# A change to a kernel

A Trainium2 kernel in raw Bass. Each change is traced through the code before it is run; then its result is given, and at the end why.

## The inputs

From the reference program:

~~~python
kernel_name = 'mk_macaron_d1_jaxref_r8_ac37a9'
_drawn_inputs = setup_inputs
def setup_inputs(seed: int=0):
    np.random.seed(seed)
    _w = jnp.asarray
    def _L0_attn_setup():
        import jax, jax.numpy as jnp
        import numpy as np
        D_MODEL = 128
        NUM_HEADS = 16
        D_K = D_MODEL // NUM_HEADS
        BATCH, SEQ = (2, 256)
        key = jax.random.key(seed)
        k = jax.random.split(key, 5)
        std = np.sqrt(2.0 / (D_MODEL + D_MODEL)).astype(np.float32)
        return {'x': jax.random.normal(k[0], (BATCH, SEQ, D_MODEL), dtype=jnp.float32), 'WQ': jax.random.normal(k[1], (D_MODEL, D_MODEL), dtype=jnp.float32) * std, 'WK': jax.random.normal(k[2], (D_MODEL, D_MODEL), dtype=jnp.float32) * std, 'WV': jax.random.normal(k[3], (D_MODEL, D_MODEL), dtype=jnp.float32) * std, 'WO': jax.random.normal(k[4], (D_MODEL, D_MODEL), dtype=jnp.float32) * std}
    _L0_attn_in = _L0_attn_setup()
    def _L0_ffn_setup():
        import jax, jax.numpy as jnp
        import numpy as np
        B, T, D, H, E, TOPK = (2, 256, 128, 256, 8, 2)
        key = jax.random.key(seed)
        ks = jax.random.split(key, 5)
        s_in = 1.0 / np.sqrt(D)
        s_hid = 1.0 / np.sqrt(H)
        return {'x': jax.random.normal(ks[0], (B, T, D), dtype=jnp.float32), 'gate_w': jax.random.normal(ks[1], (E, D), dtype=jnp.float32) * s_in, 'w1': jax.random.normal(ks[2], (E, H, D), dtype=jnp.float32) * s_in, 'w2': jax.random.normal(ks[3], (E, D, H), dtype=jnp.float32) * s_hid, 'w3': jax.random.normal(ks[4], (E, H, D), dtype=jnp.float32) * s_in}
    _L0_ffn_in = _L0_ffn_setup()
    _d = {'L0_attn_x': _L0_attn_in['x'], 'L0_attn_WQ': _L0_attn_in['WQ'], 'L0_attn_WK': _L0_attn_in['WK'], 'L0_attn_WV': _L0_attn_in['WV'], 'L0_attn_WO': _L0_attn_in['WO'], 'L0_ffn_gate_w': _L0_ffn_in['gate_w'], 'L0_ffn_w1': _L0_ffn_in['w1'], 'L0_ffn_w2': _L0_ffn_in['w2'], 'L0_ffn_w3': _L0_ffn_in['w3']}
    _x0 = _d['L0_attn_x']
    _d['L0_attn_x'] = jax.random.normal(jax.random.fold_in(jax.random.key(seed), 1), (16, 256, 128), dtype=_x0.dtype)
    del _x0
    return _d
def setup_inputs(seed=0):
    import zlib
    import numpy as np
    out = dict(_drawn_inputs(seed))
    spreads = {}
    factors = {}
    for name, (base, spread) in spreads.items():
        noise = np.random.default_rng([zlib.crc32(name.encode()), seed]).standard_normal(out[name].shape)
        drawn = base * np.exp(spread * noise) if base else spread * noise
        out[name] = jnp.asarray(drawn.astype(out[name].dtype))
    for name, factor in factors.items():
        out[name] = (out[name] * factor).astype(out[name].dtype)
    return out
~~~

## The kernel

This version passes the check below. Parts that the changes do not touch are left out, as marked.

~~~python
from contextlib import ExitStack
import numpy as np
import concourse.bass as bass
from concourse import mybir
F32 = mybir.dt.float32
F16 = mybir.dt.float16
BF16 = mybir.dt.bfloat16
I32 = mybir.dt.int32
ALU = mybir.AluOpType
ACT = mybir.ActivationFunctionType
AX = mybir.AxisListType
P = 128
D = 128
SEQ = 256
HEADS, DK = 16, 8
E, HID = 8, 256
TILES = 4
GTOK = TILES * P
CHUNKS = E * HID // P
LAG = 3
HG = 4
PAIRS = 8
HALF = 64
WSCALE = 256.0
EPS = 1e-5
NEG = -1.0e30
MLIMIT = 60000.0
SM_SCALE = DK ** -0.5
# ... lines 29 to 38 stand in the diff
NTMAX = max(NT)
RTMAX = max(RT)
ETILES = RTMAX * P // SLOTS
Y_TILE = tuple(sum(NT[:s]) for s in range(SETS))
Y_SECOND = Y_TILE[SECOND]
Y_DENSE = (0, E * BLOCKS[0])
U_TILE = tuple(y + E * BLOCKS[0] for y in Y_TILE)
U_SECOND = U_TILE[SECOND]
# ... lines 47 to 52 left out
D_Y = 2
D_IO = 4
D_YG = 4
D_XT = 6
# ... lines 57 to 63 left out
def done(n, depth=0):
    return n + 1 + depth
def build_macaron(nc, x_in, w_up1, w_up3, w_down, w_small, out, batches):
    groups = batches * SEQ // GTOK
    assert groups == GROUPS and batches == 2 * GROUPS
    rows = [n * SLOTS for n in NT]
    sorted_x = [nc.dram_tensor(f"sorted_x{k}", (rows[k], 2 * D), F16, kind="Internal").ap() for k in range(SETS)]
    qk_rows = [nc.dram_tensor(f"qk_rows{k}", (P, 4, GTOK), F16, kind="Internal").ap() for k in range(2)]
    sorted_y = [nc.dram_tensor(f"sorted_y{k}", (rows[k], D), F32, kind="Internal").ap() for k in range(SETS)]
    ctx = ExitStack()
    with ctx:
        def sb(name, shape, dt):
            return ctx.enter_context(nc.sbuf_tensor(name, shape, dt))
        def sem(name):
            return ctx.enter_context(nc.semaphore(name))
        X = sb("X", [P, groups * TILES * D], F32)
# ... lines 80 to 101 left out
        before = sb("before", [P, E, E], F32)
        tile_no = sb("tile_no", [P, NTMAX, E - 1], F32)
        stats = sb("stats", [P, TILES, 6], F32)
        meanvar = sb("meanvar", [P, TILES, 2], F32)
        var_eps = sb("var_eps", [P, TILES], F32)
        minus_half = sb("minus_half", [P, TILES], F32)
        rstd = sb("rstd", [P, TILES], F32)
        xn = sb("xn", [P, TILES, D], F32)
# ... lines 110 to 112 left out
        r_meanvar = sb("r_meanvar", [P, GROUPS, TILES, 2], F32)
        r_var_eps = sb("r_var_eps", [P, GROUPS, TILES], F32)
        r_rstd = sb("r_rstd", [P, GROUPS, TILES], F32)
        r_shift = sb("r_shift", [P, GROUPS, TILES], F32)
        r_xn = sb("r_xn", [P, 2, TILES, D], F32)
# ... lines 118 to 141 left out
        zc = sb("zc", [P, 2, 2, PAIRS, GTOK], F16)
# ... lines 143 to 151 left out
        on = sb("on", [P, 2, D], F32)
# ... lines 153 to 192 left out
        consts = sem("consts")
# ... lines 194 to 196 left out
        rstd_done = sem("rstd_done")
        xn_done = sem("xn_done")
# ... lines 199 to 206 left out
        y_added = sem("y_added")
# ... lines 208 to 219 left out
        r_mean = sem("r_mean")
        r_eps_added = sem("r_eps_added")
        r_rstd_done = sem("r_rstd_done")
        r_shift_made = sem("r_shift_made")
        r_scaled = sem("r_scaled")
        r_xn_first = sem("r_xn_first")
        r_xn_done = sem("r_xn_done")
        xs_hi = sem("xs_hi")
        xs_lo = sem("xs_lo")
        gate_step = sem("gate_step")
        gate_diff = sem("gate_diff")
# ... lines 231 to 254 left out
        qk_stored = [sem("q_stored"), sem("k_stored")]
        zc_done = [sem("zc_done0"), sem("zc_done1")]
        vaug_set = sem("vaug_set")
        zc_set = sem("zc_set")
        out_done = sem("out_done")
        held = sem("held")
        def hold(eng, what, value):
            eng.wait_ge(what, value)
            eng.sem_inc(held, 1)
# ... lines 264 to 268 left out
        CONSTS = 22
# ... lines 270 to 277 left out
        def m0_use(g, which=0):
            if g < 2 or g == 2 and which < 3:
                return M0_ATT + 4 * g + which
            if g == groups - 1:
                return M0_ATT + (37, 38, 39, 42)[which]
            return M0_ATT + 6 * g - 6 + which + (2 if which == 3 else 0)
# ... lines 284 to 288 left out
        def x_place(s, i):
            k = Y_TILE[s] + i - (Y_SECOND if s >= SECOND else 0)
            ring, first = (xt_second, D_XT) if s >= SECOND else (xt_first, 0)
# ... lines 292 to 298 left out
        EARLY = 2 * TILES
# ... lines 300 to 322 left out
            return 4 * b - 1
        def max_use(b):
# ... lines 325 to 330 stand in the diff
            g = b // 2 - 2
            return g if b % 2 == 0 and 0 <= g < LATE else None
# ... lines 333 to 336 left out
        def _(sp):
            xv = x_in.rearrange("(t p) d -> p t d", p=P)
            Xv = X[:, :].rearrange("p (t d) -> p t d", d=D)
            for g in range(groups):
                sp.dma_start(Xv[:, g * TILES:(g + 1) * TILES, :], xv[:, g * TILES:(g + 1) * TILES, :])\
                    .then_inc(x_loaded[g], 16)
                if g == 0:
                    sp.dma_start(wsmall_f[:, :], w_small).then_inc(small_loaded, 16)
            def fill(k):
                sp.dma_start(sorted_x[k].rearrange("(t p) d -> p t d", p=P),
                             zeros[:, :].unsqueeze(1).broadcast_to([P, rows[k] // P, 2 * D])).then_inc(zeroed[k], 16)
            sp.wait_ge(consts, 1)
# ... lines 349 to 354 left out
            def blank_values():
                row_of = value_row[:, :, :].rearrange("p a b -> p (a b)")
                sp.dma_start(vaug[:, :, :, :, :].rearrange("p a b c d -> p (a b c d)").rearrange("p (n c) -> p n c", c=2 * D),
                             row_of.unsqueeze(1).broadcast_to([P, 16, 2 * D])).then_inc(vaug_set, 16)
            def blank_keys():
                sp.wait_ge(w_lo, 13)
                for par in range(2):
                    for side, what in ((0, zeros), (1, ones_h)):
                        sp.dma_start(zc[:, par, side].rearrange("p a b -> p (a b)").rearrange("p (n c) -> p n c", c=2 * D),
                                     what[:, :].unsqueeze(1).broadcast_to([P, 16, 2 * D])).then_inc(zc_set, 16)
            sp.wait_ge(consts, 18)
            blank_values()
            blank_keys()
            def load(s, i):
                x, loaded, _ = x_place(s, i)
                if tile_before(s, i) is not None:
                    sp.wait_ge(h3_ready, done(tile_before(s, i)))
                sp.dma_start_transpose(x, sorted_x[s][i * SLOTS:(i + 1) * SLOTS, :]).then_inc(loaded, 16)
            def store(s, i):
                y, _ = y_place(s, i)
                sp.wait_ge(y_copied, done(Y_TILE[s] + i, D_Y))
                sp.dma_start(sorted_y[s][i * SLOTS:(i + 1) * SLOTS, :].rearrange("(u p) d -> p u d", p=P), yb[:, y])\
                    .then_inc(y_stored[y], 16)
            def keep_products(g, par, which):
# ... lines 379 to 385 stand in the diff
                hold(sp, qk_stored[side], 16 * (g + 1))
                if not isinstance(g, int) or g > 1:
                    hold(sp, st_ready, done(PAIRS * (2 * g - 3) + 4 * half + 3))
                src = qk_rows[par].rearrange("(h i) c t -> i c h t", i=2 * DK)
                pairs = slice(4 * half, 4 * half + 4)
# ... lines 391 to 396 stand in the diff
                for a in range(2):
                    r = HALF * (a + 1) - 1
                    sp.dma_start(zc[r:r + 1, (q // 2) % 2, 0, :, e * SEQ:(e + 1) * SEQ],
# ... lines 400 to 417 left out
            def experts(tiles, beside=None, first_loads=lambda s, i: -D_XT):
                for k in range(-D_XT, len(tiles)):
                    for j, (s, i) in enumerate(tiles):
                        if max(j - D_XT, first_loads(s, i)) == k:
                            if i == 0:
                                sp.wait_ge(scattered[s], 16 * 2 * RT[s])
                            load(s, i)
                    if k >= LAG:
                        store(*tiles[k - LAG])
                    if beside:
                        beside(k)
# ... lines 429 to 452 stand in the diff
                    fill(b // 2 - 2)
            experts([(s, i) for s in (2, 3) for i in range(NT[s])])
            ov = out.rearrange("(t p) d -> p t d", p=P)
            def finished(t, n):
                sp.dma_start(ov[:, t:t + n, :], Xv[:, t:t + n, :]).then_inc(out_done, 16)
            def dense_finished(m):
                sp.wait_ge(y_added, done(Y_DENSE[1] + E * m + E - 1, D_Y))
                finished(D0[1] + 2 * m, 2)
            def routed_finished(s, t, n):
                sp.wait_ge(x_sum, 2 * (A_TILE[s] + t + n))
# ... lines 463 to 472 left out
            sp.wait_ge(out_done, 16 * 10)
        @block.gpsimd
        def _(pool):
            ps = nc.gpsimd
            ps.memset(zeros[:, :], 0.0).then_inc(consts, 1)
            ps.memset(minus_half[:, :], -0.5).then_inc(consts, 1)
            ps.memset(ident[:, :], 0.0).then_inc(consts, 1)
            pool.wait_ge(consts, 3)
            ps.affine_select(out=ident[:, :], in_=ident[:, :], compare_op=ALU.not_equal, fill=1.0, base=0,
                             pattern=[[-1, P]], channel_multiplier=1).then_inc(consts, 1)
            pool.wait_ge(consts, 4)
            ps.tensor_copy(ident_h[:, :], ident[:, :]).then_inc(consts, 1)
            ps.tensor_copy(ident_b[:, :], ident[:, :]).then_inc(consts, 1)
            def routing_constants():
                ps.iota(rank[:, :, :], pattern=[[0, ALL], [-1, E]], base=E, channel_multiplier=0,
                        allow_small_or_imprecise_dtypes=True).then_inc(consts, 1)
                ps.memset(ones_b[:, :], 1.0).then_inc(consts, 1)
                ps.memset(earlier[:, :], 1.0).then_inc(consts, 1)
                ps.memset(chosen[:, RTMAX, :], 0.0).then_inc(consts, 1)
                ps.memset(before[:, :, :], 1.0).then_inc(consts, 1)
                ps.iota(bounds[:, :, :], pattern=[[0, E], [SLOTS, ETILES]], base=0, channel_multiplier=0,
                        allow_small_or_imprecise_dtypes=True).then_inc(consts, 1)
# ... lines 495 to 514 left out
            def layer_norm(n):
                hold(pool, ln_mean, TILES * (n + 1))
                ps.tensor_scalar(var_eps[:, :], meanvar[:, :, 1], EPS, None, ALU.add).then_inc(eps_added, 1)
                pool.wait_ge(eps_added, done(n))
                ps.tensor_tensor(rstd[:, :], var_eps[:, :], minus_half[:, :], ALU.pow).then_inc(rstd_done, 1)
            def route_norm(s, g, buf):
# ... lines 521 to 527 left out
                pool.wait_ge(r_eps_added, done(n))
                ps.tensor_tensor(r_rstd[:, buf, :], r_var_eps[:, buf, :], minus_half[:, :], ALU.pow)\
                    .then_inc(r_rstd_done, 1)
                if s == 0:
                    pool.wait_ge(r_rstd_done, done(n))
# ... lines 533 to 543 left out
            def scatter(s, t, pace=None, ks=range(2)):
                if t == 0 and 0 in ks:
                    pool.wait_ge(rows_done, s + 1)
                    pool.wait_ge(xs_lo, GROUPS * (s // SECOND) + -(-(R0[s] + RT[s]) // TILES))
                    pool.wait_ge(zeroed[s], 16)
                for k in ks:
                    if pace is not None:
                        pace(2 * t + k)
                    ps.indirect_dma_start(
                        out=sorted_x[s],
                        out_offset=bass.IndirectOffsetOnAxis(ap=row[:, s, k, t:t + 1], axis=0),
                        in_=xs[:, R0[s] + t, :], in_offset=None).then_inc(scattered[s], 16)
            def gather(s, t, ks=range(2)):
# ... lines 557 to 562 left out
                for k in ks:
                    ps.indirect_dma_start(
                        out=yg[:, a % D_YG, k, :], out_offset=None, in_=sorted_y[s],
# ... lines 566 to 577 stand in the diff
                    pool.wait_ge(rstd_done, done(n))
                ps.tensor_scalar(xn[:, t, :], X[:, (TILES * n + t) * D:(TILES * n + t + 1) * D], meanvar[:, t, 0:1],
                                 rstd[:, t:t + 1], ALU.subtract, ALU.mult).then_inc(xn_done, 1)
# ... lines 581 to 590 stand in the diff
                                 negmax[:, q % 2].rearrange("p h a s -> p s (h a)")[:, 0:2, :],
                                 -MLIMIT, MLIMIT, ALU.max, ALU.min).then_inc(clamp_done, 1)
            def normalise_rows(g, buf, t):
                if t == 0:
                    pool.wait_ge(r_rstd_done, done(GROUPS + g))
                    pool.wait_ge(xs_lo, GROUPS + g)
                ps.tensor_scalar(r_xn[:, g % 2, t, :], X[:, (TILES * g + t) * D:(TILES * g + t + 1) * D],
                                 r_meanvar[:, buf, t, 0:1], r_rstd[:, buf, t:t + 1], ALU.subtract, ALU.mult)\
                    .then_inc(r_xn_done, 1)
            def step(b, q, G, scores=True, ln=True, gathers=(), route=None, scatters=(None, ())):
                first, moments = scatters
# ... lines 602 to 643 left out
            for d in range(2 * RT[3]):
                pool.wait_ge(hi_done, done(U_TILE[2] + LAG + 6 * d // 10, D_H))
# ... lines 646 to 650 left out
        def _(act):
# ... lines 652 to 654 left out
            act.sem_inc(y_copied, D_Y)
# ... lines 656 to 661 left out
            def x_high(use, par):
                act.wait_ge(m0_ready, done(use))
                s_.activation(xh[:, par, :], bank[:, B_M0, :], ACT.Copy).then_inc(m0_hi, 1)
            def normalise_first(g):
                act.wait_ge(r_scaled, g + 1)
                if g >= 2:
                    act.wait_ge(xs_lo, g - 1)
                for t in range(TILES):
                    s_.activation(r_xn[:, g % 2, t, :], X[:, (TILES * g + t) * D:(TILES * g + t + 1) * D], ACT.Identity,
                                  bias=r_shift[:, g, t:t + 1], scale=r_rstd[:, g, t:t + 1])\
                        .then_inc(r_xn_first, 1)
            def rows_high(s, g):
                if s == 0:
                    act.wait_ge(r_xn_first, TILES * (g + 1))
                else:
                    act.wait_ge(r_xn_done, TILES * (g + 1))
                s_.activation(xs[:, bass.ds(TILES * g, TILES), 0:D], r_xn[:, g % 2], ACT.Copy)\
                    .then_inc(xs_hi, 1)
            def transposed_first(g):
                act.wait_ge(rt_ready, g + 1)
# ... lines 682 to 721 left out
            def y_weigh(p, m, e):
                n, k = U_DENSE[p] + E * m + e, Y_DENSE[p] + E * m + e
                act.wait_ge(y_ready, done(n, D_HID))
                if k >= D_YW:
                    act.wait_ge(y_added, done(k - D_YW, D_Y))
# ... lines 727 to 729 left out
            def experts(s, end, beside=None):
                for i in range(NT[s]):
                    y_copy(s, i)
                    ahead(U_TILE[s] + i + LAG, 0, end)
                    if i + LAG == NT[s] - 1 and s == 3:
                        block_copy(1, 0)
                    if beside:
                        beside(i + LAG)
# ... lines 738 to 747 left out
            def weight_high(k):
                for n, w in enumerate((w1h, w3h, w2h)):
                    act.wait_ge(w_loaded[3 * k + n], 16)
# ... lines 751 to 757 stand in the diff
                if g >= 4:
                    weight_high(g - 4)
                if g == 6:
                    tanh(0, 0, R0[1])
            transposed_first(GROUPS - 1)
            block_copy(0, 0)
# ... lines 764 to 770 stand in the diff
                act.wait_ge(m0_ready, done(m0_use(G, 1)))
                s_.activation(qksplit[:, par, 1, :], bank[:, B_M0, :], ACT.Copy, scale=1.0 / WSCALE)\
                    .then_inc(m0_hi, 1)
            def k_high(G, par):
                act.wait_ge(m0_ready, done(m0_use(G, 2)))
                s_.activation(qksplit[:, par, 2, :], bank[:, B_M0, :], ACT.Copy, scale=1.0 / WSCALE)\
                    .then_inc(m0_hi, 1)
            def v_copy(G, par):
                act.wait_ge(m0_ready, done(m0_use(G, 3)))
# ... lines 780 to 782 left out
            def o_copy(b, q, half):
                act.wait_ge(pv_done, done(4 * b + 2 * half + 1, D_PT))
# ... lines 785 to 795 left out
            def step(b, q, G, prev=True, route=None, ready=None):
                late = route is not None and route < LATE
                for u in range(PAIRS):
# ... lines 799 to 832 left out
                    if route is not None:
                        if u == (6 if late else 4):
# ... lines 835 to 858 stand in the diff
            o_copy(batches - 1, 3, 1)
            def last_group(slot):
                if slot == 3:
                    tanh(3, R0[3], RT[3])
# ... lines 863 to 876 left out
        def _(dve):
# ... lines 878 to 880 left out
            dve.sem_inc(y_added, D_Y)
# ... lines 882 to 885 left out
            def x_tile(t, n=1):
                return X[:, bass.ds(t * D, n * D)]
            def ln_stat(n, t, tile):
                v_.bn_stats(stats[:, t, :], x_tile(tile)).then_inc(ln_stats, 1)
            def ln_mean_of(n, t):
                hold(dve, ln_stats, TILES * n + t + 1)
                v_.bn_aggr(meanvar[:, t, :], stats[:, t, :]).then_inc(ln_mean, 1)
            def x_low(n_hi, use, par):
                dve.wait_ge(m0_hi, done(n_hi))
                v_.tensor_tensor(xl[:, par, :], bank[:, B_M0, :], xh[:, par, :], ALU.subtract)\
                    .then_inc(m0_freed, 1)
            def hi_use(g):
                return 3 * g
# ... lines 899 to 936 left out
            def first(src, peak, which, hot, t0, n):
# ... lines 938 to 956 left out
            def places(s):
                n = RT[s]
                dve.wait_ge(m0_ready, done(M0_SUMS[s]))
                total = bank[:, B_M0, n * E:(n + 1) * E]
                link(v_.tensor_tensor(over[:, :, :], total.unsqueeze(2).broadcast_to([P, E, ETILES]),
                                      bounds[:, :, :], ALU.is_gt))
                link(v_.tensor_reduce(ntiles[:, :], over[:, :, :], AX.X, ALU.add))
                link(v_.tensor_tensor(shares[:, :, :], ntiles[:, :].unsqueeze(1).broadcast_to([P, E, E]),
                                      before[:, :, :], ALU.mult))
                link(v_.tensor_reduce(start[:, :], shares[:, :, :], AX.X, ALU.add))
                v_.scalar_tensor_tensor(place[:, 0:n, :],
                                        start[:, :].unsqueeze(1).broadcast_to([P, n, E]), float(SLOTS),
                                        bank[:, B_M0, 0:n * E].rearrange("p (a b) -> p a b", b=E),
                                        ALU.mult, ALU.add).then_inc(m0_freed, 1)
# ... lines 971 to 977 left out
            def tile_experts(s):
                n = NT[s]
                link(v_.tensor_tensor(passed[:, 0:n, :], tile_no[:, 0:n, :],
                                      start[:, 1:E].unsqueeze(1).broadcast_to([P, n, E - 1]),
                                      ALU.is_ge))
                link(v_.tensor_reduce(expert[:, 0:n], passed[:, 0:n, :], AX.X, ALU.add))
                v_.tensor_scalar(woffset[:, s, 0:n], expert[:, 0:n], float(HID), None, ALU.mult)\
                    .then_inc(tiles_done, 1)
# ... lines 986 to 1005 left out
            def product(n):
# ... lines 1007 to 1010 left out
                v_.scalar_tensor_tensor(prod[:, n % D_H], bank[:, B_H3 + n % 2, :], 1.0 / WSCALE,
                                        silu[:, n % D_H], ALU.mult, ALU.mult).then_inc(prod_done, 1)
            def add(s, t):
                a = A_TILE[s] + t
                buf, tile = a % D_YG, R0[s] + t
                dve.wait_ge(gathered[buf], 32 * (a // D_YG + 1))
                for k in range(2):
                    v_.scalar_tensor_tensor(x_tile(tile), yg[:, buf, k, :],
                                            weight[:, s // SECOND, k, tile:tile + 1],
                                            x_tile(tile), ALU.mult, ALU.add).then_inc(x_sum, 1)
                    dve.wait_ge(x_sum, 2 * a + k + 1)
            def weighted_add(p, m, e):
                k = Y_DENSE[p] + E * m + e
                dve.wait_ge(y_weighted, 2 * (k + 1))
                if e > 0:
                    dve.wait_ge(y_added, done(k - 1, D_Y))
                tiles = x_tile(D0[p] + 2 * m, 2)
                v_.tensor_tensor(tiles, yw[:, k % D_YW, :], tiles, ALU.add).then_inc(y_added, 1)
# ... lines 1029 to 1044 left out
            def weight_low(k):
                cols = slice(k * 512, (k + 1) * 512)
                for n, (hi, lo) in enumerate(((w1h, w1l), (w3h, w3l), (w2h, w2l))):
                    dve.wait_ge(w_hi, 2 + 3 * k + n)
                    v_.scalar_tensor_tensor(lo[:, cols], wstage[:, 3 * k + n, :], WSCALE, hi[:, cols],
                                            ALU.mult, ALU.subtract).then_inc(w_lo, 1)
# ... lines 1051 to 1057 stand in the diff
                    logits_first(g - 2)
                if g == 5:
                    dve.wait_ge(rg_copied, 4)
                    dve.wait_ge(consts, 15)
                    highest(0, R0[1])
# ... lines 1063 to 1072 stand in the diff
                    weight_low(0)
                if g == 6:
                    weights(0, 0, 0, R0[1])
                    combine(0)
            weight_low(1)
            tile_experts(0)
# ... lines 1079 to 1084 left out
            product(2)
            low_part(1)
# ... lines 1087 to 1104 stand in the diff
                dve.wait_ge(m0_hi, done(3 * G + 1))
                v_.scalar_tensor_tensor(qksplit[:, par, 0, :], bank[:, B_M0, :], 1.0 / WSCALE,
                                        qksplit[:, par, 1, :], ALU.mult, ALU.subtract).then_inc(m0_freed, 1)
            def k_low(G, par):
                dve.wait_ge(m0_hi, done(3 * G + 2))
                v_.scalar_tensor_tensor(qksplit[:, par, 3, :], bank[:, B_M0, :], 1.0 / WSCALE,
                                        qksplit[:, par, 2, :], ALU.mult, ALU.subtract).then_inc(m0_freed, 1)
            def row_max(b, q, k, b0=B_S):
                dve.wait_ge(s_ready, done(PAIRS * b + k))
                v_.tensor_reduce(negmax[:, q % 2, k],
                                 bank[:, b0:b0 + 2, 0:384].rearrange("p a (s k) -> p a s k", k=P),
                                 AX.X, ALU.max, negate=True).then_inc(s_reduced, 1)
            def combine_max(b, q):
                dve.wait_ge(s_reduced, done(PAIRS * b + PAIRS - 1, D_S))
                part = negmax[:, q % 2].rearrange("p h a s -> p s (h a)")
                v_.tensor_tensor(part[:, 1, :], part[:, 1, :], part[:, 2, :], ALU.min).then_inc(m_combined, 1)
            def o_norm(b, use):
                view = bank[:, B_Y[0]:B_Y[0] + 2, :].rearrange("p b (h r) -> p b h r", r=32)
                dve.wait_ge(m1_ready, done(use))
                v_.reciprocal(rden[:, :, :], view[:, :, :, DK]).then_inc(rden_done, 1)
# ... lines 1125 to 1132 left out
            def step(b, q, G, prev=True, adds=(), route=None, ready=None, buf=None):
                odd = q % 2 == 1
                late = route is not None and route < LATE
                for k in range(PAIRS):
# ... lines 1137 to 1147 left out
                    if odd and G_ok(G + 2):
                        if k == delayed(b):
                            x_low(hi_use(G + 2), m0_use(G + 2), (q // 2) % 2)
                        if k == 2 + delayed(b):
                            q_low(G + 2, (q // 2) % 2)
                        if k == 4 + delayed(b):
# ... lines 1154 to 1160 stand in the diff
                        if k == 0:
                            if not late:
                                dve.wait_ge(m1_freed, m1_use(b))
                                row_stats(route, buf, range(TILES))
                            row_means(1, route, buf, range(2 if late else 0, TILES))
                        if route >= BY_POOL:
# ... lines 1167 to 1197 left out
                    if not odd and G_ok(G + 2):
# ... lines 1199 to 1201 left out
                        if k == (0 if prev else 1):
                            for t in range(TILES):
                                ln_mean_of(G + 2, t)
                    if odd and G_ok(G + 3) and k in (3, 5):
                        for t in range(k - 3, k - 1):
                            ln_stat(G + 3, t, TILES * (G + 3) + t)
            def paced_adds(unit):
# ... lines 1209 to 1249 stand in the diff
            o_norm(batches, M1_TAIL)
            second(R0[3], RT[3], 3)
            product(U_SECOND)
            product(U_SECOND + 1)
            low_part(U_SECOND)
            x_add(batches, M1_TAIL + 2)
            product(U_SECOND + 2)
# ... lines 1257 to 1259 left out
            def last_group(unit):
# ... lines 1261 to 1283 left out
                paced_adds(unit)
            units(U_SECOND + LAG, U_DENSE[1] + LAG, last_group)
            dense(1, paced_adds)
        @block.tensor
        def _(pe):
            t_ = nc.tensor
            pe.sem_inc(y_ready, D_HID)
            pe.sem_inc(pv_done, D_PT)
            def x_transpose(n, use):
                pe.wait_ge(xn_done, TILES * (n + 1))
                if not isinstance(use, int) or use > 0:
                    pe.wait_ge(m0_freed, use)
                for t in range(TILES):
                    last = t_.transpose(bank[:, B_M0, t * P:(t + 1) * P], xn[:, t, :], ident[:, :])
                last.then_inc(m0_ready, 1)
# ... lines 1299 to 1320 left out
            def transpose_first(g):
                pe.wait_ge(xs_lo, g + 1)
# ... lines 1323 to 1330 left out
            def transpose_rows(g, halves=range(2)):
# ... lines 1332 to 1334 left out
                if 1 in halves:
                    pe.wait_ge(xs_lo, GROUPS + g + 1)
# ... lines 1337 to 1433 left out
            def dense_down(p, m, e):
# ... lines 1435 to 1437 left out
                elif p == 1:
                    pe.wait_ge(y_copied, done(sum(NT) - 2 + n, D_Y))
                down(U_DENSE[p] + n, e * HID)
            def experts(s, beside=None):
                for i in range(NT[s]):
                    tile_down(s, i)
                    later = i + LAG - NT[s]
                    if later < 0:
                        tile_up(s, i + LAG, (lambda: block_parts(1, 0)) if s == 3 and later == -1 else None)
                    elif s in (0, 2):
                        tile_up(s + 1, later)
                    elif s == 3:
                        dense_up(1, 0, later)
                    if beside:
                        beside(i + LAG)
# ... lines 1453 to 1466 left out
            pe.wait_ge(consts, 6)
            pe.wait_ge(w_lo, 1)
            transpose_first(0)
            for g in range(1, GROUPS):
                if g == 5:
                    pe.wait_ge(consts, 15)
# ... lines 1473 to 1476 left out
            block_parts(0, 0)
            pe.wait_ge(rg_copied, GROUPS)
# ... lines 1479 to 1485 stand in the diff
            dense(0, first_columns)
            WQ, WK, WV, WO = (slice(k * D, (k + 1) * D) for k in range(4))
            def project(G, par, which):
                use = m0_use(G, 1 + which)
                pe.wait_ge(m0_freed, use)
                if which < 2:
                    w = (WQ, WK)[which]
                    last = split_product(bank[:, B_M0, :], wsh[:, w], wsl[:, w], xh[:, par, :], xl[:, par, :])
                else:
                    for t in range(TILES):
                        toks = slice(t * P, (t + 1) * P)
                        last = split_product(bank[:, B_M0, toks], xh[:, par, toks], xl[:, par, toks],
                                             wsh[:, WV], wsl[:, WV])
                last.then_inc(m0_ready, 1)
            def side(a):
                return slice(HALF * a, HALF * (a + 1))
# ... lines 1502 to 1508 stand in the diff
                    q0 = e * SEQ + qb * P
                    for a in range(2):
                        rows = slice(HALF * a, HALF * (a + 1) - 1)
                        for g in range(2):
                            t_.matmul(bank[side(g), b0 + a, qb * P:(qb + 1) * P + qb * P],
                                      zc[rows, par, 0, u, q0 + HALF * g:q0 + HALF * (g + 1)],
# ... lines 1515 to 1595 left out
            def step(b, q, G, prev=True, route=None, ready=None):
# ... lines 1597 to 1600 left out
                for u in range(PAIRS):
# ... lines 1602 to 1645 left out
                    if u == 7:
# ... lines 1647 to 1649 left out
                        if not odd and G_ok(G + 2) and not delayed(b + 1):
                            x_transpose(G + 2, m0_use(G + 2))
                        if b == ROUTED:
# ... lines 1653 to 1684 stand in the diff
            o_back(batches, 0, M1_TAIL, range(FRONT, HG))
            pe.wait_ge(exp_done, done(PAIRS * batches - 1, D_ST))
            tile_up(2, 0)
# ... lines 1688 to 1723 left out
~~~

## The check

Each version is built for the chip and then run in the instruction-level simulator with its race detector on. The run must end, and the outputs must be finite and agree with the reference within bounds. A version can fail by a data race, a semaphore race, a deadlock, NaN or inf, wrong values, a read of memory that it has not written, or a refusal by the build. The simulator fills memory that was never written with NaN and refuses most reads of bytes that still belong to an earlier tile.

## Change 1, to the kernel above

~~~diff
--- before.py
+++ after.py
@@ -29,10 +29,10 @@
 SLOTS = 256
 GROUPS = 8
 ALL = GROUPS * TILES
-R0 = (0, 16, 0, 16)
+R0 = (4, 16, 0, 16)
 RT = (12, 16, 16, 10)
 SETS, SECOND = 4, 2
-D0 = (12, 26)
+D0 = (0, 26)
 DT = (4, 6)
 BLOCKS = tuple(n // 2 for n in DT)
 NT = tuple((2 * n * P + E * (SLOTS - 1)) // SLOTS for n in RT)
@@ -325,6 +325,9 @@
             return m1_use(b) + 2
         M1_TAIL = m1_use(batches)
         LATE, BY_POOL = GROUPS - 2, 4
+        MERGED = 2
+        def zc_count(half, groups):
+            return 96 * (groups if half == 0 else max(0, groups - MERGED))
         def routed_in(b):
             return b // 2 - 1 if b % 2 and b > 1 else None
         def finished_in(b):
@@ -379,7 +382,7 @@
                 hold(sp, m0_freed, m0_use(g, 1 + which) + 1)
                 for half in range(2):
                     if not isinstance(g, int) or g > 1:
-                        hold(sp, zc_done[half], 96 * (g - 1))
+                        hold(sp, zc_done[half], zc_count(half, g - 1))
                 comps = slice(2 * which, 2 * which + 2)
                 sp.dma_start(qk_rows[par][:, comps, :], qksplit[:, par, comps]).then_inc(qk_stored[which], 16)
             def stack(g, par, half, side):
@@ -391,6 +394,12 @@
                 for r, part in enumerate(((1, 1, 0), (2, 3, 2))[side]):
                     sp.dma_start(zc[r:P:8, par, side, pairs, :], src[:, part, pairs, :])\
                         .then_inc(zc_done[half], 16)
+            def stack_whole(g, par, side, rows):
+                hold(sp, qk_stored[side], 16 * (g + 1))
+                src = qk_rows[par].rearrange("(h i) c t -> i c h t", i=2 * DK)
+                for r in rows:
+                    part = ((1, 1, 0), (2, 3, 2))[side][r]
+                    sp.dma_start(zc[r:P:8, par, side], src[:, part]).then_inc(zc_done[0], 16)
             def place_max(b, q):
                 hold(sp, m1_freed, (max_use(b - 1) + 1) if not isinstance(b, int) or b > 0 else 1)
                 e = q % 2
@@ -429,24 +438,24 @@
                 for tile in tiles[-LAG:]:
                     store(*tile)
             def first_groups(k):
+                if k == NT[0] - 1:
+                    for which in range(2):
+                        keep_products(0, 0, which)
+                if k == NT[0] + 1:
+                    sp.wait_ge(zc_set, 64)
+                if NT[0] + 1 <= k < NT[0] + 4:
+                    n = 2 * (k - NT[0] - 1)
+                    for side, r in (divmod(n, 3), divmod(n + 1, 3)):
+                        stack_whole(0, 0, side, [r])
                 if k == Y_SECOND - LAG - 1:
                     for which in range(2):
-                        keep_products(0, 0, which)
-                if k == Y_SECOND - LAG:
-                    sp.wait_ge(consts, CONSTS)
-                    sp.wait_ge(zc_set, 64)
-                    for half in range(2):
-                        for side in range(2):
-                            stack(0, 0, half, side)
+                        keep_products(1, 1, which)
             def second_set(s, i):
                 return Y_TILE[s] - 2 + max(0, i - 1) if s > 0 else -D_XT
             experts([(s, i) for s in range(SECOND) for i in range(NT[s])], first_groups, second_set)
-            keep_products(1, 1, 0)
+            for side in range(2):
+                stack_whole(1, 1, side, range(3))
             place_max(0, 0)
-            keep_products(1, 1, 1)
-            for half in range(2):
-                for side in range(2):
-                    stack(1, 1, half, side)
             for b in range(batches):
                 step(b, b % 4, b // 2)
                 if b in (8, 10):
@@ -566,12 +575,34 @@
                         in_offset=bass.IndirectOffsetOnAxis(ap=row[:, s, k, t:t + 1], axis=0))\
                         .then_inc(gathered[a % D_YG], 16)
             routing_constants()
-            for g in range(GROUPS):
+            def route_norm_pair(g):
+                both = slice(g, g + 2)
+                hold(pool, r_mean, TILES * (g + 2))
+                ps.tensor_scalar(r_var_eps[:, both, :], r_meanvar[:, both, :, 1], EPS, None, ALU.add)\
+                    .then_inc(r_eps_added, 2)
+                pool.wait_ge(r_eps_added, g + 2)
+                ps.tensor_tensor(r_rstd[:, both, :], r_var_eps[:, both, :],
+                                 minus_half[:, :].unsqueeze(1).broadcast_to([P, 2, TILES]), ALU.pow)\
+                    .then_inc(r_rstd_done, 2)
+            def normalise_first(g):
+                pool.wait_ge(r_rstd_done, g // 2 * 2 + 2)
+                pool.wait_ge(xs_lo, g - 1)
+                for t in range(TILES):
+                    ps.tensor_scalar(r_xn[:, g % 2, t, :], X[:, (TILES * g + t) * D:(TILES * g + t + 1) * D],
+                                     r_meanvar[:, g, t, 0:1], r_rstd[:, g, t:t + 1], ALU.subtract, ALU.mult)\
+                        .then_inc(r_xn_first, 1)
+            for g in range(BY_POOL):
                 route_norm(0, g, g)
+            for g in range(BY_POOL, GROUPS, 2):
+                route_norm_pair(g)
+            for g in range(BY_POOL, GROUPS):
+                normalise_first(g)
             for t in range(RT[0]):
                 scatter(0, t, first_pace)
             for t in range(RT[1]):
                 scatter(1, t, lambda n: first_pace(2 * RT[0] + n))
+                if t == 5:
+                    layer_norm(0)
             masks()
             def normalise(n, t):
                 if t == 0:
@@ -581,10 +612,10 @@
             for d, (s, t, k) in enumerate(GATHERS[0]):
                 pool.wait_ge(y_ready, done(gather_unit(0, d), D_HID))
                 gather(s, t, [k])
-                if d in (10, 20):
-                    layer_norm(d // 20)
+                if d == 10:
+                    layer_norm(1)
                     for tile in range(TILES):
-                        normalise(d // 20, tile)
+                        normalise(1, tile)
             def clamp(b, q):
                 hold(pool, m_combined, done(b))
                 ps.tensor_scalar(negmax_h[:, q % 2],
@@ -751,7 +782,8 @@
                     s_.activation(w[:, k * 512:(k + 1) * 512], wstage[:, 3 * k + n, :], ACT.Copy,
                                   scale=WSCALE).then_inc(w_hi, 1)
             for g in range(GROUPS):
-                normalise_first(g)
+                if g < BY_POOL:
+                    normalise_first(g)
                 rows_high(0, g)
                 if g >= 1:
                     transposed_first(g - 1)
@@ -764,7 +796,7 @@
             for i in range(LAG):
                 ahead(i, 0, U_SECOND)
             def second_gates(n):
-                if n == 8:
+                if n == 7:
                     tanh(1, R0[1], RT[1])
             dense(0, U_SECOND, second_gates)
             def q_high(G, par):
@@ -835,24 +867,27 @@
                             rows_high(1, route)
                         if u == 6 and not late:
                             transposed(route)
-            def first_groups(slot):
-                first = NT[1] - 6
-                if slot == first:
+            def dense_group(slot):
+                if slot == 12:
                     x_high(m0_use(0), 0)
-                if slot == first + 1:
+                if slot == 14:
                     q_high(0, 0)
-                if slot == first + 2:
+                if slot == 16:
                     k_high(0, 0)
-                if slot == first + 3:
+                if slot == 18:
                     act.wait_ge(vaug_set, 16)
                     v_copy(0, 0)
-            experts(0, U_SECOND)
-            experts(1, U_SECOND, first_groups)
+            def next_group(slot):
+                if slot == 17:
+                    x_high(m0_use(1), 1)
+                if slot == 18:
+                    q_high(1, 1)
+                if slot == 19:
+                    k_high(1, 1)
+            experts(0, U_SECOND, dense_group)
+            experts(1, U_SECOND, next_group)
             s_.activation(warm[:, 0:1], wsmall_f[:, 0:1], ACT.Exp)
-            x_high(m0_use(1), 1)
-            q_high(1, 1)
             max_copy(0, 0, 0)
-            k_high(1, 1)
             for b in range(batches):
                 step(b, b % 4, b // 2, prev=b > 0, route=routed_in(b), ready=finished_in(b))
             s_.activation(warm[:, 1:2], wsmall_f[:, 0:1], ACT.Silu)
@@ -1051,7 +1086,7 @@
             def statistics_first(g):
                 dve.wait_ge(x_loaded[g], 16)
                 statistics(0, g, g)
-            for g in range(4):
+            for g in range(6):
                 statistics_first(g)
             for g in range(GROUPS):
                 if g >= 2:
@@ -1063,10 +1098,7 @@
                     second(0, R0[1], 0)
                 rows_low(0, g)
                 if g < 2:
-                    statistics_first(4 + g)
-                if g == 2:
-                    statistics_first(6)
-                    statistics_first(7)
+                    statistics_first(6 + g)
                 if g == 5:
                     places(0)
                     rows_of_tokens(0)
@@ -1087,18 +1119,18 @@
             def second_set(n):
                 if n == 1:
                     weight_low(3)
-                if n == 4:
+                if n == 3:
                     dve.wait_ge(rg_copied, GROUPS)
                     highest(R0[1], RT[1])
-                if n == 6:
+                if n == 5:
                     second(R0[1], RT[1], 1)
+                if n == 8:
+                    places(1)
                 if n == 9:
-                    places(1)
-                if n == 10:
                     rows_of_tokens(1)
+                if n == 11:
+                    tile_experts(1)
                 if n == 12:
-                    tile_experts(1)
-                if n == 13:
                     weights(1, 0, R0[1], RT[1])
             dense(0, second_set)
             def q_low(G, par):
@@ -1154,7 +1186,7 @@
                             k_low(G + 2, (q // 2) % 2)
                     if k == 4 and ready is not None:
                         logits(ready)
-                    for moment, (s, t) in zip((2, 3, 4, 6), adds):
+                    for moment, s, t in adds:
                         if k == moment and 0 <= t < RT[s]:
                             add(s, t)
                     if route is not None:
@@ -1209,41 +1241,57 @@
                 for d, (s, t, k) in enumerate(GATHERS[1]):
                     if k == 1 and unit == gather_unit(1, d) + LAG:
                         add(s, t)
+            def normalise(n, t):
+                if t == 0:
+                    dve.wait_ge(rstd_done, done(n))
+                v_.tensor_scalar(xn[:, t, :], x_tile(TILES * n + t), meanvar[:, t, 0:1], rstd[:, t:t + 1],
+                                 ALU.subtract, ALU.mult).then_inc(xn_done, 1)
             def first_groups(unit):
+                slot = unit + LAG - U_TILE[0]
+                if slot == 4:
+                    dve.wait_ge(y_added, done(Y_DENSE[1] - 1, D_Y))
+                if slot in (4, 5):
+                    for t in range(2 * slot - 8, 2 * slot - 6):
+                        ln_stat(0, t, t)
+                if slot == 6:
+                    for t in range(TILES):
+                        ln_mean_of(0, t)
+                if slot in (10, 11):
+                    for t in range(2 * slot - 20, 2 * slot - 18):
+                        normalise(0, t)
+                if slot == 13:
+                    x_low(hi_use(0), m0_use(0), 0)
+                if slot == 15:
+                    q_low(0, 0)
+                if slot == 17:
+                    k_low(0, 0)
                 slot = unit + LAG - U_TILE[1]
                 if unit in ADDED:
                     add(0, ADDED.index(unit))
-                for t, moment in enumerate((9, 11, 13, 13, 20, 20, 21, 22)):
+                for t, moment in enumerate((9, 11, 13, 13)):
                     if slot == moment:
-                        ln_stat(t // TILES, t % TILES, t)
-                if slot in (13, 22):
+                        ln_stat(1, t, TILES + t)
+                if slot == 13:
                     for t in range(TILES):
-                        ln_mean_of(slot // 22, t)
+                        ln_mean_of(1, t)
                 if slot == 17:
-                    x_low(hi_use(0), m0_use(0), 0)
+                    x_low(hi_use(1), m0_use(1), 1)
                 if slot == 18:
-                    q_low(0, 0)
+                    q_low(1, 1)
                 if slot == 19:
-                    k_low(0, 0)
+                    k_low(1, 1)
             units(U_TILE[0] + LAG, U_SECOND, first_groups)
             low_part(U_SECOND - 1)
             for k in range(PAIRS):
                 row_max(0, 0, k, score_banks(k))
-                if k == 4:
-                    add(0, EARLY)
-                if k == 5:
-                    x_low(hi_use(1), m0_use(1), 1)
             combine_max(0, 0)
-            q_low(1, 1)
             for k in range(AHEAD):
                 row_max(1, 1, k, score_banks(k))
-                if k == 1:
-                    k_low(1, 1)
-                if k > 0:
-                    add(0, EARLY + k)
+            FIRST_ADDS = [(2 + v, 0, EARLY + v) for v in range(4)] + [(6, 1, 0)]
             for b in range(batches):
                 step(b, b % 4, b // 2, prev=b > 0,
-                     adds=[(1, 2 * b - 3 + v) for v in range(4)] if b % 2 == 0 else (),
+                     adds=() if b % 2 else FIRST_ADDS if b == 0 else
+                     [((2, 3, 4, 6)[v], 1, 2 * b - 3 + v) for v in range(4)],
                      route=routed_in(b), ready=finished_in(b), buf=b // 2 % 2)
             dve.wait_ge(m0_freed, m0_route(GROUPS - 2) + 2)
             highest(R0[3], RT[3])
@@ -1479,7 +1527,7 @@
             for i in range(LAG):
                 dense_up(0, 0, i)
             def first_columns(n):
-                if n == 8:
+                if n == 7:
                     sums(1)
                 if n >= 6:
                     weight_columns(0, PIECE)
@@ -1502,7 +1550,7 @@
             def score_products(b, q, u, G_z=None, b0=B_S, spare=0):
                 par, e = (q // 2) % 2, q % 2
                 if G_z is not None and u % 4 == 0:
-                    pe.wait_ge(zc_done[u // 4], 96 * (G_z + 1))
+                    pe.wait_ge(zc_done[u // 4], zc_count(u // 4, G_z + 1))
                 if not spare or PAIRS * b + u > spare:
                     pe.wait_ge(s_reduced, freed(PAIRS * b + u) - spare)
                 for qb in range(2):
@@ -1653,32 +1701,31 @@
                             sums(2)
                     if b == ROUTED + 2:
                         weight_columns(2, PIECE)
-            def second_columns(slot):
+            def dense_group(slot):
                 if slot >= NT[0] - 8:
                     weight_columns(1, PIECE)
-            def first_groups(slot):
-                first = NT[1] - 6
-                if slot == first:
+                if slot == 12:
                     x_transpose(0, m0_use(0))
-                if first < slot <= first + 3:
-                    project(0, 0, slot - first - 1)
-            experts(0, second_columns)
-            experts(1, first_groups)
+                if slot in (14, 16, 18):
+                    project(0, 0, (slot - 14) // 2)
+            def next_group(slot):
+                if slot == 17:
+                    x_transpose(1, m0_use(1))
+                if slot in (18, 19):
+                    project(1, 1, slot - 18)
+            experts(0, dense_group)
+            experts(1, next_group)
+            pe.wait_ge(consts, CONSTS)
             for k in range(PAIRS):
                 score_products(0, 0, k, 0, score_banks(k), 1)
                 score_masks(score_banks(k))
-                if k == 4:
-                    x_transpose(1, m0_use(1))
-                if k == 6:
-                    project(1, 1, 0)
             for k in range(AHEAD):
                 score_products(1, 1, k, None, score_banks(k), 1)
                 score_masks(score_banks(k))
-                if k == 0:
+                if k == 1:
                     pe.wait_ge(vaug_set, 16)
                     pe.wait_ge(y_copied, done(Y_SECOND - 1, D_Y))
                     max_transpose(0, 0, 0)
-                    project(1, 1, 1)
             for b in range(batches):
                 step(b, b % 4, b // 2, prev=b > 0, route=routed_in(b), ready=finished_in(b))
             values(batches - 1, 3, 3)
~~~

### Trace

1. Hunks in order, without judgement.
 - `R0` becomes (4, 16, 0, 16) and `D0` becomes (0, 26), so the dense and routed tiles of set 0 move.
 - `MERGED` and `zc_count` are new. `keep_products` and `score_products` use them for the `zc_done` thresholds.
 - `stack_whole` is new: DMAs from `qk_rows` into `zc`, counting on `zc_done[0]` only.
 - SP issues the group 0 and group 1 products and stacks earlier. Its `consts` wait of 22 moves to PE.
 - Pool gains `route_norm_pair`, and `normalise_first` for g = 4..7 (`r_xn`, `r_xn_first`). It also runs `layer_norm(0)` after scatter 5 of set 1.
 - ACT runs `normalise_first` only for g < 4. Its tanh moves from 8 to 7, and `x_high`, `q_high`, `k_high` and `v_copy` move.
 - DVE computes six groups of statistics up front, normalises group 0 into `xn`, and moves its second-set, group 0 and group 1 work and its adds.
 - PE moves `sums(1)`, `x_transpose` and `project`.

2. Sizes and ranges. `R0[0]=4` with `RT[0]=12` covers tiles 4..15, and D0 covers 0..3, so together they cover 0..15 as the old values did. NT[0] = (3072+2040)//256 = 19, NT[1] = (4096+2040)//256 = 23, and Y_SECOND = 42. `scatter(0, 0)` waits for `xs_lo` at ceil(16/4) = 4, which matches tile 15. These ranges close.

3. `zc_count`. Each `stack_whole` group posts 2 sides x 3 rows x 16 = 96 on `zc_done[0]`. For G_z = 0 the thresholds are 96 for half 0 and 0 for half 1. The whole-width copy is covered by the first wait, on the in-order PE. For G_z = 2 they are 288 and 96, and `stack(2)` posts 48 per side on each half, so the totals agree. The arithmetic is sound.

4. Can group 1's stack increments meet PE's wait of 96 in place of group 0's? Formerly SP ran `place_max(0, 0)`, holding `m1_freed` at 1, before `stack(1, ...)`. The printed chain places PE's first `max_transpose(0, 0, 0)` after the group 0 scores, which had already waited for 96. Now `stack_whole(1, 1, side, range(3))` comes before `place_max`. It holds only `qk_stored[side]` at 32, and `keep_products(1, ...)` holds `m0_freed` and skips `zc_done` because g > 1 is false. No printed line waits on `zc_done[0]` itself before group 1 issues. The Trainium skill's DMA page says that two DMAs in flight on one semaphore can satisfy a wait before the earlier one has fully landed, and that completion is not FIFO for the issuing engine. In practice many expert tiles lie between the two, so the values are probably right.

5. Pool's `normalise_first`. `r_rstd_done` is waited for at 6 for g = 4 and 5, and at 8 for g = 6 and 7. Pool posts 4 singles and then 2 per pair, giving 6 and 8. The pair reads `r_meanvar` of g and g+1 after `r_mean` reaches 4(g+2): 24, then 32. DVE supplies six groups before its loop and groups 6 and 7 in iterations 0 and 1, so there is no cycle. The operands are SBUF only and legal for Pool.

6. Who increments `r_xn_first`? ACT does in `normalise_first(0..3)`, four per group, and Pool now does for groups 4..7. The consumer is ACT: `act.wait_ge(r_xn_first, TILES * (g + 1))`. Suspicion: can Pool's group 4 increments count towards ACT's wait for group 3?
 - ACT, g = 3: `act.wait_ge(xs_lo, g - 1)` needs 2. Then come four activations into `r_xn[:, 1]`, then `rows_high(0, 3)` waits for 16.
 - Pool, g = 4: `pool.wait_ge(xs_lo, g - 1)` needs 3, then four `tensor_scalar` into `r_xn[:, 0]`, each incrementing the same semaphore.
 - `xs_lo` = 3 means that DVE's `rows_low(0, 2)` is done. That follows ACT's `rows_high(0, 2)` but says nothing about ACT's group 3 activations, which need only `xs_lo` = 2.
 
 With 12 from groups 0..2, two of ACT's group 3 and two of Pool's group 4 make 16. `rows_high(0, 3)` could then read `r_xn[:, 1]` while ACT's third and fourth activations are still unfinished. Nothing printed closes this. The four activations and the wait sit on one queue, but ACT issuing in order is not a completion guarantee; the wait was there for that purpose.

7. The boundary at g = 5. Pool waits for `xs_lo` = 4, which requires `rows_low(0, 3)`, hence `rows_high(0, 3)` past its wait of 16. Later groups are posted by Pool alone. The buffer `r_xn[:, 0]` written for g = 4 was last read for group 2, and `xs_lo` = 3 closes that. Only the handover from 3 to 4 is open.

8. `xn_done` also changes engines. DVE posts 4 for group 0 and Pool posts 4 for group 1. Pool's `layer_norm(1)` needs `ln_mean` = 8, which DVE posts after its `x_low(hi_use(0), ...)`. That `x_low` waits for ACT's copy of the group 0 transpose, so PE's wait of 4 is already past. This same order protects `xn`, `rstd` and `meanvar`. It closes.

9. PE's `consts` wait of 22 precedes the first mask use, replacing SP's. `vaug_set` is still awaited by ACT before `v_copy` and by PE. The `units` loop that feeds DVE's slots is left out, so whether slots 4 and 5 are visited cannot be settled from the printed lines. Pool's `layer_norm(0)` waits on DVE slot 6, and the remaining set 1 scatters are needed by SP only near tile 17, so the printed lines show no cycle.

10. Weighing: the `r_xn_first` handover comes first in the run, during the first routing. ACT's wait of 16 can be met by increments of two unordered engines. Values would probably survive the usual timing, but the race detector runs on every version. The forecast is a semaphore race.

Verdict before the run: it fails with a semaphore race (chance of passing: 12 in 100).

### Result

The version failed with a semaphore race.

~~~text
SemaphoreRace: Activation (I-2105) waits for semaphore $155 r_xn_first >= 16, which can be met by Activation (I-2100) (incremented it to 13), Activation (I-2101) (incremented it to 14), Activation (I-2102) (incremented it to 15), Activation (I-2103) (incremented it to 16) and also by Pool (I-857) (incremented it to 17), Pool (I-858) (incremented it to 18), Pool (I-859) (incremented it to 19), Pool (I-860) (incremented it to 20): on hardware the wait may pass after either.
~~~

## Trying a fix

Step 6 found this: ACT's wait for `r_xn_first >= 16` before `rows_high(0, 3)` (I-2105) counts I-2100 to I-2103, but Pool's group 4, I-857 to I-860, is released by `xs_lo` at 3. For step 4's `zc_done[0]` at 96 a direct wait on SP is added too.

~~~diff
--- before.py
+++ after.py
@@ -454,4 +454,5 @@
                 return Y_TILE[s] - 2 + max(0, i - 1) if s > 0 else -D_XT
             experts([(s, i) for s in range(SECOND) for i in range(NT[s])], first_groups, second_set)
+            sp.wait_ge(zc_done[0], zc_count(0, 1))
             for side in range(2):
                 stack_whole(1, 1, side, range(3))
@@ -587,5 +588,5 @@
             def normalise_first(g):
                 pool.wait_ge(r_rstd_done, g // 2 * 2 + 2)
-                pool.wait_ge(xs_lo, g - 1)
+                pool.wait_ge(xs_lo, max(g - 1, BY_POOL))
                 for t in range(TILES):
                     ps.tensor_scalar(r_xn[:, g % 2, t, :], X[:, (TILES * g + t) * D:(TILES * g + t + 1) * D],
~~~

`xs_lo` at 4 follows `rows_high(0, 3)`, whose wait for 16 has then passed; group 3 needs nothing of Pool's group 4, so no cycle arises. SP's wait for 96 puts group 1's stack increments after all six group 0 copies, which are already issued. The remaining risk is a hidden fault in left-out lines, likely the yg gathers beside the delayed set 0 adds, or a slot count. A pass is more likely than not. Chance of passing: 70 in 100.

The patched version passed the check.

The pass confirms the gate at `xs_lo` 4; the patched version was not run on a chip. The body of `rows_low` is left out, so that `xs_lo` at 4 follows `rows_high(0, 3)` rests on lines not printed and on the pass. The gate asks slightly more than needed: `xs_hi` at 4, beside the old wait for `xs_lo` at 3, would already show that the wait passed, so Pool's group 4 now also waits for `rows_low(0, 3)`. The `zc_done[0]` hunk only adds a direct wait: by step 4 the order was likely there without it. The forecast's hidden fault in left-out lines, a guess, did not appear.

## Why change 1 failed

The rule, that no other increment may be able to meet the wait, comes from the message; an uncounted one is safe when ordered after the wait or after the counted ones. In the passing kernel before the change, ACT alone made all eight groups, so its wait had a single source.

A chip could be harmed too. The Trainium skill's VectorE page reports a ScalarE accumulator output read stale as the next op's `scale` operand without a semaphore. An early pass would remove the protection on `r_xn[:, 1]`. No run showed such a corruption.

The trace in hindsight. The forecast of a semaphore race was right, and step 6 decided it.

Step 4's `zc_done[0]` wait was never named by a message, and the check stopped at the first fault. Its "probably right" is a guess from distance. Step 9 rested on the left-out `units` loop; the passing run, which keeps those slots, leaves no hang there in the simulator. Step 8's ordering of `xn_done` holds on the printed lines, and the patched version passes with that counter still shared.

To carry over. When part of a loop's producers moves to another engine but keeps the same counting semaphore, check at the handover that the new engine's first increment is ordered after the old engine's last one or after the wait that counts that last one. A gate that proves only an earlier group finished is not enough.
